# A change to a kernel

A Trainium2 kernel in raw Bass. Each change is traced through the code before it is run; then its result is given, and at the end why.

## The inputs

From the reference program:

~~~python
kernel_name = 'mk_prb_d1_jaxref_r8_938b06'
~~~

The reference program's inputs, by name, type and shape:

~~~text
L0_attn_x: float32 [16, 256, 128]
L0_attn_ln1_w: float32 [128]
L0_attn_ln1_b: float32 [128]
L0_attn_Wqk: float32 [32, 128]
L0_attn_bqk: float32 [32]
L0_attn_Wv: float32 [256, 128]
L0_attn_bv: float32 [256]
L0_attn_Wg: float32 [256, 128]
L0_attn_bg: float32 [256]
L0_attn_Wo: float32 [128, 256]
L0_attn_bo: float32 [128]
L0_attn_ln2_w: float32 [128]
L0_attn_ln2_b: float32 [128]
L0_attn_gamma: float32 [4, 32]
L0_attn_beta: float32 [4, 32]
L0_attn_pos_emb: float32 [65]
L0_ffn_W_r: float32 [128, 128]
L0_ffn_W_k: float32 [128, 128]
L0_ffn_W_v: float32 [128, 128]
L0_ffn_mu_r: float32 [128]
L0_ffn_mu_k: float32 [128]
~~~

## The kernel

This version passes the check below. Parts that the changes do not touch are left out, as marked.

~~~python
from contextlib import ExitStack
import concourse.bass as bass
from concourse import mybir
# ... lines 4 to 9 stand in the diff
D = 128
QK = 32
E = 256
EC = E // P
GROUP = 64
UNIT = 512
NB = UNIT // SEQ
NT = UNIT // P
MAX_REL = 32
EPS = 1e-5
W_QK, W_V, W_G, W_O, W_R, W_K, W_F = 0, 64, 320, 576, 832, 960, 1088
W_ALL = 1216
V_LN1W, V_LN1B, V_MUR, V_MUK, V_BG, V_BQK, V_HEADS = 0, 1, 2, 3, 4, 6, 7
V_ALL = 11
C_ID, C_ROPE, C_HEADEYE, C_MASK, C_SEL, C_SPLIT = 0, 128, 384, 416, 544, 672
C_ALL = 675
def block_kernel(nc, x, weights, vectors, bv, bo, ln2_w, ln2_b, pos_emb, consts, out):
    tokens = x.shape[0] * x.shape[1]
    units = tokens // UNIT
    assert x.shape[1] == SEQ and tokens % UNIT == 0 and units % 2 == 0 and units >= 4
    x_units = x.rearrange("(u b) (t p) d -> u p (b t) d", b=NB, p=P)
    out_units = out.rearrange("(u b) (t p) d -> u p (b t) d", b=NB, p=P)
    scratch = nc.dram_tensor("bias_rows", (GROUP, P), F32, kind="Internal").ap()
    with ExitStack() as ctx:
        def sb(name, shape, dt=F32):
            return ctx.enter_context(nc.sbuf_tensor(name, shape, dt))
        def sem(name):
            return ctx.enter_context(nc.semaphore(name))
        w = sb("w", [P, W_ALL])
        vec = sb("vec", [P, V_ALL])
        cst = sb("cst", [P, C_ALL])
        brow = sb("brow", [P, E + D])
        bhi = sb("bhi", [P, E + D], BF16)
        bmid = sb("bmid", [P, E + D], BF16)
        brest = sb("brest", [P, E + D])
        brest2 = sb("brest2", [P, E + D])
        bsum = sb("bsum", [P, E + D])
        bsum2 = sb("bsum2", [P, E + D])
        bv3 = sb("bv3", [P, 2, E], BF16)
        bo3 = sb("bo3", [P, NT, D], BF16)
        ones = sb("ones", [P, P], BF16)
        ln2w = sb("ln2w", [P, D])
        ln2b = sb("ln2b", [P, D])
        pos = sb("pos", [2 * MAX_REL + 1, 1])
        posb = sb("posb", [2 * MAX_REL + 1, GROUP])
# ... lines 55 to 77 stand in the diff
        kr = sb("kr", [P, UNIT])
        kact = sb("kact", [P, UNIT])
        rt = sb("rt", [P, UNIT])
        ffn = sb("ffn", [P, UNIT])
        xb = sb("xb", [P, NT, D])
# ... lines 83 to 96 stand in the diff
        mv2 = sb("mv2", [P, NT, 2])
        var3 = sb("var3", [P, NT])
        rstd3 = sb("rstd3", [P, NT])
        o1 = sb("o1", [P, NT, D])
        Y = sb("Y", [P, NT, D])
# ... lines 102 to 113 stand in the diff
        biasrow_stored, bias_loaded = sem("biasrow_stored"), sem("bias_loaded")
        x_loaded = [sem(f"x_loaded{p}") for p in range(2)]
# ... lines 116 to 151 stand in the diff
        def _(sp):
# ... lines 153 to 169 stand in the diff
                sp.dma_start(out_units[u], Y[:]).then_inc(y_stored, 16)
            slot(0, 0, True)
            with sp.Fori(0, units // 2 - 2) as j:
                slot(j, 1, True)
                slot(j + 1, 0, True)
            slot(units // 2 - 2, 1, True)
            slot(units // 2 - 1, 0, False)
            slot(units // 2 - 1, 1, False)
            sp.wait_ge(y_stored, 16 * units)
# ... lines 179 to 402 stand in the diff
            act.dma_start(vec[:], vectors).then_inc(vec_loaded, 16)
            act.dma_start(pos[:], pos_emb.unsqueeze(1)).then_inc(pos_loaded, 16)
            act.dma_start(brow[:, 0:E], bv.unsqueeze(0).to_broadcast([P, E])).then_inc(brow_loaded, 16)
            act.dma_start(brow[:, E:E + D], bo.unsqueeze(0).to_broadcast([P, D])).then_inc(brow_loaded, 16)
            act.dma_start(ln2w[:], ln2_w.unsqueeze(0).to_broadcast([P, D])).then_inc(ln2_loaded, 16)
# ... lines 408 to 419 stand in the diff
                               ACT.Identity).then_inc(xnT_ready, 1)
            def silu_qk(n):
# ... lines 422 to 458 stand in the diff
                act.activation(kr[:], p_k, ACT.Relu).then_inc(kr_ready, 1)
                act.wait_ge(r_done, u + 1)
# ... lines 461 to 544 stand in the diff
                pe.matmul(p_k, w[:, W_K:W_K + D], xk[:].rearrange("p b n -> p (b n)"),
                          start=True, stop=True).then_inc(k_done, 1)
                if later(u):
                    pe.wait_ge(o1_ready, NT * u)
                for t in range(NT):
                    last = pe.matmul(p_r[:, tile(t)], xr[:].rearrange("p b n -> p (b n)")[:, tile(t)],
                                     w[:, W_R:W_R + D], start=True, stop=True)
# ... lines 552 to 564 stand in the diff
                        pe.matmul(p_att[:, c, tile(t)], v[:, t, c * P:(c + 1) * P], a2[:, t, :],
                                  start=(t == 0), stop=False, skip_group_check=True)
                pe.wait_ge(kact_ready, u + 1)
                for t in range(NT):
                    last = pe.matmul(p_ffn[:, tile(t)], kact[:, tile(t)], wf[:],
                                     start=True, stop=True)
# ... lines 571 to 594 stand in the diff
                          start=True, stop=False, skip_group_check=True)
                pe.wait_ge(gated_ready, EC * (u + 1))
                for t in range(NT):
                    for c in range(EC):
                        last = pe.matmul(p_o[:, tile(t)], gated[:, c, tile(t)],
                                         w[:, W_O + c * D:W_O + (c + 1) * D], start=False,
                                         stop=(c == EC - 1), skip_group_check=True)
                last.then_inc(o_done, 1)
# ... lines 603 to 608 stand in the diff
    half = QK // 2
    c = np.zeros((P, C_ALL), np.float32)
    c[:, C_ID:C_ID + P] = np.eye(P)
    inv = np.float32(10000.0) ** (-np.arange(half, dtype=np.float32) / np.float32(half))
    angle = np.arange(SEQ, dtype=np.float32)[None, :] * inv.astype(np.float32)[:, None]
    cos, sin = np.cos(angle.astype(np.float64)), np.sin(angle.astype(np.float64))
    table = np.concatenate([cos, cos, -sin, sin])
    c[:, C_ROPE:C_ROPE + SEQ] = np.concatenate([table, table])
    c[:, C_HEADEYE:C_HEADEYE + QK] = np.tile(np.eye(QK), (4, 1))
    block = np.arange(P) // GROUP
    c[:, C_MASK:C_MASK + P] = np.where(block[:, None] == block[None, :], 0.0, -3e38)
    away = np.minimum(np.abs(np.arange(P) - (GROUP - 1)), MAX_REL)
    c[:, C_SEL:C_SEL + P] = np.arange(P)[:, None] == away[None, :]
    c[0:3, C_SPLIT:C_SPLIT + 3] = np.eye(3)
    return c
def kernel(L0_attn_x, L0_attn_ln1_w, L0_attn_ln1_b, L0_attn_Wqk, L0_attn_bqk, L0_attn_Wv, L0_attn_bv,
           L0_attn_Wg, L0_attn_bg, L0_attn_Wo, L0_attn_bo, L0_attn_ln2_w, L0_attn_ln2_b, L0_attn_gamma,
           L0_attn_beta, L0_attn_pos_emb, L0_ffn_W_r, L0_ffn_W_k, L0_ffn_W_v, L0_ffn_mu_r, L0_ffn_mu_k):
    import numpy as np
    import concourse.bacc as bacc
    from concourse.bass_utils import run_bass_kernel_spmd
    x = np.ascontiguousarray(L0_attn_x)
    half = QK // 2
    swap = np.r_[half:QK, 0:half]
# ... lines 633 to 637 left out
    vectors[:, V_LN1W] = L0_attn_ln1_w
    vectors[:, V_LN1B] = L0_attn_ln1_b
    vectors[:, V_MUR] = L0_ffn_mu_r
    vectors[:, V_MUK] = L0_ffn_mu_k
    vectors[:, V_BG:V_BG + EC] = np.asarray(L0_attn_bg).reshape(EC, P).T
    bqk, gamma, beta = np.asarray(L0_attn_bqk), np.asarray(L0_attn_gamma), np.asarray(L0_attn_beta)
    vectors[0:2 * QK, V_BQK] = np.concatenate([bqk, bqk[swap]])
# ... lines 645 to 658 left out
~~~

## The check

Each version is built for the chip and then run in the instruction-level simulator with its race detector on. The run must end, and the outputs must be finite and agree with the reference within bounds. A version can fail by a data race, a semaphore race, a deadlock, NaN or inf, wrong values, a read of memory that it has not written, or a refusal by the build. The simulator fills memory that was never written with NaN and refuses most reads of bytes that still belong to an earlier tile.

## Change 1, to the kernel above

~~~diff
--- before.py
+++ after.py
@@ -4,6 +4,7 @@
 ALU = mybir.AluOpType
 ACT = mybir.ActivationFunctionType
 F32 = mybir.dt.float32
+F32R = mybir.dt.float32r
 BF16 = mybir.dt.bfloat16
 P = 128
 SEQ = 256
@@ -55,23 +56,24 @@
         biasrow = sb("biasrow", [GROUP, P])
         bias = sb("bias", [P, P])
         heads = sb("heads", [P, 4 * QK])
-        mhalf = sb("mhalf", [P, NT])
-        eps = sb("eps", [P, NT])
+        mhalf = sb("mhalf", [P, 2, NT])
         wf = sb("wf", [P, D])
+        wn = sb("wn", [P, W_O])
+        whi = sb("whi", [P, W_O], F32R)
+        wlo = sb("wlo", [P, W_O], F32R)
+        ln1b_wide = sb("ln1b_wide", [P, P])
+        pbias = sb("pbias", [P, EC + 1])
         X = [sb(f"X{p}", [P, NT, D]) for p in range(2)]
         st = sb("st", [P, NT, 6])
         mv = sb("mv", [P, NT, 2])
-        var1 = sb("var1", [P, NT])
-        rstd1 = sb("rstd1", [P, NT])
-        var2a = sb("var2a", [P, NT])
-        var2b = sb("var2b", [P, NT])
-        var2 = sb("var2", [P, NT])
-        rstd12a = sb("rstd12a", [P, NT])
-        rstd12 = sb("rstd12", [P, NT])
+        var = sb("var", [P, 2, NT])
+        rstd = sb("rstd", [P, 2, NT])
+        shift1 = sb("shift1", [P, NT])
         xn = sb("xn", [P, NT, D])
         xa = sb("xa", [P, NT, D])
         xnT = sb("xnT", [P, NB, SEQ + 1])
-        xaT = sb("xaT", [P, UNIT])
+        xhi = sb("xhi", [P, UNIT], F32R)
+        xlo = sb("xlo", [P, UNIT], F32R)
         step = sb("step", [P, NB, SEQ])
         xr = sb("xr", [P, NB, SEQ])
         xk = sb("xk", [P, NB, SEQ])
@@ -83,14 +85,13 @@
         rest = sb("rest", [P, UNIT])
         s = sb("s", [2 * QK, UNIT])
         Z = sb("Z", [P, NB, SEQ])
-        q = sb("q", [2 * QK, UNIT])
+        hd = sb("hd", [P, UNIT])
         k = sb("k", [QK, UNIT])
         lk = sb("lk", [P, NT, QK])
         v = sb("v", [P, NT, E])
         g = [sb(f"g{p}", [P, EC, UNIT]) for p in range(2)]
         a1 = sb("a1", [P, NT, P])
         a2 = sb("a2", [P, NT, P])
-        kvT = sb("kvT", [P, NB * EC, QK])
         kv = sb("kv", [2 * QK, NB, E])
         gated = sb("gated", [P, EC, UNIT])
         st2 = sb("st2", [P, NT, 6])
@@ -102,12 +103,13 @@
         ps = ctx.enter_context(nc.psum_tensor("ps", [P, 8, 512], F32))
         ident = cst[:, C_ID:C_ID + P]
         rope = cst[:, C_ROPE:C_ROPE + SEQ]
-        p_lk = p_kvT = p_qk = ps[:, 0, :]
-        p_heads = p_k = p_kv = ps[:, 1, :]
+        p_lk = p_kv = p_qk = ps[:, 0, :]
+        p_heads = p_k = ps[:, 1, :]
         p_r = p_o = ps[:, 2, :]
         p_att = p_v = ps[:, 3:5, :]
         p_scores = p_ffn = ps[:, 5, :]
         p_xn, p_xa = ps[:, 6, :], ps[:, 7, :]
+        p_posrow = ps[0:GROUP, 3, 0:P]
         p_g = ps[:, 6:8, :]
         w_loaded, vec_loaded, cst_loaded = sem("w_loaded"), sem("vec_loaded"), sem("cst_loaded")
         brow_loaded, ln2_loaded, pos_loaded = sem("brow_loaded"), sem("ln2_loaded"), sem("pos_loaded")
@@ -116,36 +118,38 @@
         y_stored = sem("y_stored")
         setup_dve, setup_pe, setup_pool = sem("setup_dve"), sem("setup_pe"), sem("setup_pool")
         split_step = sem("split_step")
-        stats_ready, aggr_ready = sem("stats_ready"), sem("aggr_ready")
-        pool_small = sem("pool_small")
-        rstd1_ready, rstd3_ready = sem("rstd1_ready"), sem("rstd3_ready")
-        xn_ready, xT_done = sem("xn_ready"), sem("xT_done")
-        xaT_ready, xnT_ready = sem("xaT_ready"), sem("xnT_ready")
+        w_split, pbias_done, pbias_ready = sem("w_split"), sem("pbias_done"), sem("pbias_ready")
+        stats_ready, aggr_ready, var_ready = sem("stats_ready"), sem("aggr_ready"), sem("var_ready")
+        rstd_ready, shift1_ready = sem("rstd_ready"), sem("shift1_ready")
+        xa_ready, xn_ready, xT_done = sem("xa_ready"), sem("xn_ready"), sem("xT_done")
+        xhi_ready, xlo_ready, xnT_ready = sem("xhi_ready"), sem("xlo_ready"), sem("xnT_ready")
         step_ready, mix_ready = sem("step_ready"), sem("mix_ready")
         qk_done, s_ready, Z_ready = sem("qk_done"), sem("s_ready"), sem("Z_ready")
         heads_done, lk_done = sem("heads_done"), sem("lk_done")
-        q_ready, lk_ready = sem("q_ready"), sem("lk_ready")
+        heads_ready, lk_ready = sem("heads_ready"), sem("lk_ready")
         g_done, g_ready, v_done, v_ready = sem("g_done"), sem("g_ready"), sem("v_done"), sem("v_ready")
         scores_done, a1_ready, a2_ready = sem("scores_done"), sem("a1_ready"), sem("a2_ready")
         k_done, kr_ready, kact_ready = sem("k_done"), sem("kr_ready"), sem("kact_ready")
         r_done, rt_ready = sem("r_done"), sem("rt_ready")
         ffnv_done, ffn_ready, xb_ready, rest_ready = (
             sem("ffnv_done"), sem("ffn_ready"), sem("xb_ready"), sem("rest_ready"))
-        kvT_done, kvT_ready, kv_done, kv_ready = (
-            sem("kvT_done"), sem("kvT_ready"), sem("kv_done"), sem("kv_ready"))
+        kv_done, kv_ready = sem("kv_done"), sem("kv_ready")
         att_done, gated_ready, o_done = sem("att_done"), sem("gated_ready"), sem("o_done")
-        stats3_ready, aggr3_ready, o1_ready, y_ready = (
-            sem("stats3_ready"), sem("aggr3_ready"), sem("o1_ready"), sem("y_ready"))
+        stats3_ready, aggr3_ready, var3_ready, rstd3_ready, o1_ready, y_ready = (
+            sem("stats3_ready"), sem("aggr3_ready"), sem("var3_ready"), sem("rstd3_ready"),
+            sem("o1_ready"), sem("y_ready"))
         block = ctx.enter_context(nc.Block())
         def later(u):
             return not isinstance(u, int) or u > 0
-        def pipeline(eng, first, slot):
+        def pipeline(eng, first, slot, last=None):
             first()
             slot(0, 0, True)
             with eng.Fori(0, units // 2 - 1) as j:
                 slot(j, 1, True)
                 slot(j + 1, 0, True)
             slot(units // 2 - 1, 1, False)
+            if last:
+                last()
         def following(i, p):
             return (i, 1) if p == 0 else (i + 1, 0)
         @block.sync
@@ -153,17 +157,19 @@
             sp.dma_start(X[0][:], x_units[0]).then_inc(x_loaded[0], 16)
             sp.dma_start(w[:], weights).then_inc(w_loaded, 16)
             sp.dma_start(X[1][:], x_units[1]).then_inc(x_loaded[1], 16)
-            sp.wait_ge(setup_dve, 2)
+            sp.wait_ge(setup_dve, 3)
             sp.dma_start(scratch, biasrow[:]).then_inc(biasrow_stored, 16)
             sp.wait_ge(biasrow_stored, 16)
             skewed = bass.AP(scratch.tensor, GROUP - 1, [[P - 1, GROUP], [1, GROUP]])
-            sp.wait_ge(setup_dve, 3)
+            sp.wait_ge(setup_dve, 4)
             for h in range(P // GROUP):
                 at = slice(h * GROUP, (h + 1) * GROUP)
                 sp.dma_start(bias[at, at], skewed).then_inc(bias_loaded, 16)
             def slot(i, p, load):
                 u = i * 2 + p
                 if load:
+                    sp.wait_ge(xa_ready, u + 1)
+                    sp.wait_ge(xn_ready, u + 1)
                     sp.wait_ge(xb_ready, u + 1)
                     sp.dma_start(X[p][:], x_units[u + 2]).then_inc(x_loaded[p], 16)
                 sp.wait_ge(y_ready, NT * (u + 1))
@@ -179,224 +185,258 @@
         @block.gpsimd
         def _(pool):
             pool.memset(mhalf[:], -0.5).then_inc(setup_pool, 1)
-            pool.memset(eps[:], EPS).then_inc(setup_pool, 1)
             pool.memset(ones[:], 1.0).then_inc(setup_pool, 1)
             for b in range(NB):
                 pool.memset(xnT[:, b, 0:1], 0.0).then_inc(setup_pool, 1)
-            pool.wait_ge(setup_pool, 3 + NB)
+            pool.wait_ge(setup_pool, 2 + NB)
             pool.wait_ge(cst_loaded, 16)
-            def rstds(i, p, n):
-                base = n * 5
-                pool.wait_ge(aggr_ready, NT * (n + 1))
-                pool.tensor_tensor(var1[:], mv[:, :, 1], eps[:], ALU.add).then_inc(pool_small, 1)
-                pool.wait_ge(pool_small, base + 1)
-                if later(n):
+            def rstds(n):
+                pool.wait_ge(var_ready, 2 * (n + 1))
+                if later(n):
+                    pool.wait_ge(xa_ready, n)
                     pool.wait_ge(xn_ready, n)
-                pool.tensor_tensor(rstd1[:], var1[:], mhalf[:], ALU.pow).then_inc(pool_small, 1)
-                pool.wait_ge(pool_small, base + 2)
-                pool.tensor_tensor(var2a[:], rstd1[:], rstd1[:], ALU.mult).then_inc(pool_small, 1)
-                pool.wait_ge(pool_small, base + 3)
-                pool.tensor_tensor(var2b[:], var2a[:], mv[:, :, 1], ALU.mult).then_inc(pool_small, 1)
-                pool.wait_ge(pool_small, base + 4)
-                pool.tensor_tensor(var2[:], var2b[:], eps[:], ALU.add).then_inc(pool_small, 1)
-                pool.wait_ge(pool_small, base + 5)
-                pool.tensor_tensor(rstd12a[:], var2[:], mhalf[:], ALU.pow).then_inc(rstd1_ready, 1)
-                pool.wait_ge(rstd1_ready, 2 * n + 1)
-                pool.tensor_tensor(rstd12[:], rstd12a[:], rstd1[:], ALU.mult).then_inc(rstd1_ready, 1)
-            def rotate(n):
-                pool.wait_ge(s_ready, n + 1)
-                if later(n):
-                    pool.wait_ge(lk_done, n)
+                pool.tensor_tensor(rstd[:], var[:], mhalf[:], ALU.pow).then_inc(rstd_ready, 1)
+            def first():
+                rstds(0)
+            def slot(i, p, more):
+                u = i * 2 + p
+                pool.wait_ge(xnT_ready, u + 1)
+                if later(u):
+                    pool.wait_ge(mix_ready, 2 * u)
+                pool.tensor_tensor(step[:], xnT[:, :, 1:SEQ + 1], xnT[:, :, 0:SEQ],
+                                   ALU.subtract).then_inc(step_ready, 1)
+                if more:
+                    rstds(u + 1)
+                pool.wait_ge(s_ready, u + 1)
+                if later(u):
+                    pool.wait_ge(heads_done, u)
                 pool.tensor_tensor(Z[0:2 * QK, :, :], s[:].rearrange("p (b n) -> p b n", b=NB),
                                    rope[0:2 * QK, :].unsqueeze(1).to_broadcast([2 * QK, NB, SEQ]),
                                    ALU.mult).then_inc(Z_ready, 1)
-            def shift(n):
-                pool.wait_ge(xnT_ready, n + 1)
-                if later(n):
-                    pool.wait_ge(mix_ready, 2 * n)
-                pool.tensor_tensor(step[:], xnT[:, :, 1:SEQ + 1], xnT[:, :, 0:SEQ],
-                                   ALU.subtract).then_inc(step_ready, 1)
-            def first():
-                rstds(0, 0, 0)
-                rotate(0)
-                shift(0)
-            def slot(i, p, more):
-                u = i * 2 + p
-                if more:
-                    rstds(i, p, u + 1)
-                pool.wait_ge(kr_ready, u + 1)
-                if later(u):
-                    pool.wait_ge(ffnv_done, u)
-                pool.tensor_tensor(kact[:], kr[:], kr[:], ALU.mult).then_inc(kact_ready, 1)
                 pool.wait_ge(ln2_loaded, 32)
                 pool.wait_ge(x_loaded[p], 16 * (i + 1))
                 if later(u):
                     pool.wait_ge(rest_ready, u)
                 pool.tensor_tensor(xb[:], X[p][:], ln2b[:].unsqueeze(1).to_broadcast([P, NT, D]),
                                    ALU.add).then_inc(xb_ready, 1)
+                if later(u):
+                    rstd3s(u - 1)
+                pool.wait_ge(kr_ready, u + 1)
+                if later(u):
+                    pool.wait_ge(ffnv_done, u)
+                pool.tensor_tensor(kact[:], kr[:], kr[:], ALU.mult).then_inc(kact_ready, 1)
                 pool.wait_ge(ffn_ready, u + 1)
                 pool.wait_ge(xb_ready, u + 1)
                 if later(u):
                     pool.wait_ge(y_ready, NT * u)
                 pool.tensor_tensor(rest[:], ffn[:], xb[:].rearrange("p t d -> p (t d)"),
                                    ALU.add).then_inc(rest_ready, 1)
-                if more:
-                    rotate(u + 1)
-                    shift(u + 1)
-                pool.wait_ge(aggr3_ready, NT * (u + 1))
-                pool.tensor_tensor(var3[:], mv2[:, :, 1], eps[:], ALU.add).then_inc(rstd3_ready, 1)
-                pool.wait_ge(rstd3_ready, 2 * u + 1)
-                if later(u):
-                    pool.wait_ge(y_ready, NT * u)
-                pool.tensor_tensor(rstd3[:], var3[:], mhalf[:], ALU.pow).then_inc(rstd3_ready, 1)
-            pipeline(pool, first, slot)
+            def rstd3s(n):
+                pool.wait_ge(var3_ready, n + 1)
+                if later(n):
+                    pool.wait_ge(y_ready, NT * n)
+                pool.tensor_tensor(rstd3[:], var3[:], mhalf[:, 0, :], ALU.pow).then_inc(rstd3_ready, 1)
+            def last():
+                rstd3s(units - 1)
+            pipeline(pool, first, slot, last)
         @block.vector
         def _(dve):
             def put(ins, n):
                 ins.then_inc(split_step, 1)
                 dve.wait_ge(split_step, n)
-            def biases():
+            def split_weights():
+                dve.wait_ge(w_loaded, 16)
+                dve.tensor_scalar(wn[:], w[:, 0:W_O], vec[:, V_LN1W:V_LN1W + 1], None, ALU.mult
+                                  ).then_inc(w_split, 1)
+                dve.wait_ge(w_split, 1)
+                dve.tensor_copy(whi[:], wn[:]).then_inc(w_split, 1)
+                dve.wait_ge(w_split, 2)
+                dve.tensor_tensor(wlo[:], wn[:], whi[:].bitcast(F32), ALU.subtract
+                                  ).then_inc(w_split, 1)
+            def column_biases():
+                dve.wait_ge(pbias_done, 1)
+                dve.tensor_tensor(pbias[:], vec[:, V_BG:V_BG + EC + 1], p_scores[:, E:E + EC + 1],
+                                  ALU.add).then_inc(pbias_ready, 1)
+            def row_biases():
                 dve.wait_ge(brow_loaded, 32)
-                put(dve.tensor_copy(bhi[:], brow[:]), 1)
-                put(dve.tensor_tensor(brest[:], brow[:], bhi[:], ALU.subtract), 2)
-                put(dve.tensor_copy(bmid[:], brest[:]), 3)
-                put(dve.tensor_tensor(brest2[:], brest[:], bmid[:], ALU.subtract), 4)
+                put(dve.tensor_tensor(brow[:, 0:E], brow[:, 0:E], p_scores[:, 0:E], ALU.add), 1)
+                put(dve.tensor_copy(bhi[:], brow[:]), 2)
+                put(dve.tensor_tensor(brest[:], brow[:], bhi[:], ALU.subtract), 3)
+                put(dve.tensor_copy(bmid[:], brest[:]), 4)
+                put(dve.tensor_tensor(brest2[:], brest[:], bmid[:], ALU.subtract), 5)
                 split = cst[:, C_SPLIT:C_SPLIT + 3]
-                put(dve.tensor_scalar(bsum[:], bhi[:], split[:, 0:1], None, ALU.mult), 5)
+                put(dve.tensor_scalar(bsum[:], bhi[:], split[:, 0:1], None, ALU.mult), 6)
                 put(dve.scalar_tensor_tensor(out=bsum2[:], in0=bmid[:], scalar=split[:, 1:2],
-                                             in1=bsum[:], op0=ALU.mult, op1=ALU.add), 6)
+                                             in1=bsum[:], op0=ALU.mult, op1=ALU.add), 7)
                 put(dve.scalar_tensor_tensor(out=bsum[:], in0=brest2[:], scalar=split[:, 2:3],
-                                             in1=bsum2[:], op0=ALU.mult, op1=ALU.add), 7)
+                                             in1=bsum2[:], op0=ALU.mult, op1=ALU.add), 8)
                 dve.tensor_copy(bv3[:], bsum[:, 0:E].unsqueeze(1).to_broadcast([P, 2, E])
                                 ).then_inc(setup_dve, 1)
-                dve.wait_ge(w_loaded, 16)
-                dve.tensor_scalar(wf[:], w[:, W_F:W_F + D], 0.5, None, ALU.mult).then_inc(setup_dve, 1)
                 dve.tensor_copy(bo3[:], bsum[:, E:E + D].unsqueeze(1).to_broadcast([P, NT, D])
                                 ).then_inc(setup_dve, 1)
+                dve.tensor_scalar(wf[:], w[:, W_F:W_F + D], 0.5, None, ALU.mult).then_inc(setup_dve, 1)
             def head_matrix():
-                dve.wait_ge(cst_loaded, 16)
-                dve.wait_ge(vec_loaded, 16)
                 for h in range(4):
                     dve.tensor_scalar(heads[:, h * QK:(h + 1) * QK], cst[:, C_HEADEYE:C_HEADEYE + QK],
                                       vec[:, V_HEADS + h:V_HEADS + h + 1], None, ALU.mult
                                       ).then_inc(setup_dve, 1)
                 for b in range(NB):
                     dve.tensor_copy(Z[2 * QK:P, b, :], rope[2 * QK:P, :]).then_inc(setup_dve, 1)
-            def position_bias():
+            def wide_columns():
+                dve.wait_ge(cst_loaded, 16)
+                dve.wait_ge(vec_loaded, 16)
+                dve.tensor_scalar(ln1b_wide[:], cst[:, C_ID:C_ID + P], 0.0,
+                                  vec[:, V_LN1B:V_LN1B + 1], ALU.mult, ALU.add).then_inc(setup_dve, 1)
                 dve.wait_ge(pos_loaded, 16)
                 dve.tensor_scalar(posb[:], cst[0:2 * MAX_REL + 1, C_ID:C_ID + GROUP], 0.0,
                                   pos[:, 0:1], ALU.mult, ALU.add).then_inc(setup_dve, 1)
+            def position_bias():
                 dve.wait_ge(setup_pe, 1)
-                dve.tensor_copy(biasrow[:], p_scores[0:GROUP, 0:P]).then_inc(setup_dve, 1)
+                dve.tensor_copy(biasrow[:], p_posrow).then_inc(setup_dve, 1)
                 dve.tensor_copy(bias[:], cst[:, C_MASK:C_MASK + P]).then_inc(setup_dve, 1)
             def stats(i, p, n):
                 dve.wait_ge(x_loaded[p], 16 * (i + 1))
                 for t in range(NT):
                     dve.bn_stats(st[:, t, :], X[p][:, t, :]).then_inc(stats_ready, 1)
-            def aggregate():
+            def variances(n):
                 for t in range(NT):
                     dve.bn_aggr(mv[:, t, :], st[:, t, :]).then_inc(aggr_ready, 1)
-            def norm(p, n):
-                dve.wait_ge(rstd1_ready, 2 * (n + 1))
+                dve.wait_ge(aggr_ready, NT * (n + 1))
+                dve.tensor_scalar(var[:, 0, :], mv[:, :, 1], EPS, None, ALU.add
+                                  ).then_inc(var_ready, 1)
+                dve.tensor_scalar(var[:, 1, :], mv[:, :, 1], 1.0 + EPS, EPS * EPS, ALU.mult, ALU.add
+                                  ).then_inc(var_ready, 1)
+            def shift(n):
+                dve.wait_ge(rstd_ready, n + 1)
+                if later(n):
+                    dve.wait_ge(xn_ready, n)
+                dve.scalar_tensor_tensor(out=shift1[:], in0=mv[:, :, 0], scalar=-1.0,
+                                         in1=rstd[:, 0, :], op0=ALU.mult, op1=ALU.mult
+                                         ).then_inc(shift1_ready, 1)
+            def norm_twice(p, n):
+                dve.wait_ge(rstd_ready, n + 1)
                 if later(n):
                     dve.wait_ge(xT_done, n)
                 for t in range(NT):
-                    dve.tensor_scalar(xa[:, t, :], X[p][:, t, :], mv[:, t, 0:1], rstd12[:, t:t + 1],
-                                      ALU.subtract, ALU.mult)
-                for t in range(NT):
-                    last = dve.tensor_scalar(xn[:, t, :], X[p][:, t, :], mv[:, t, 0:1],
-                                             rstd1[:, t:t + 1], ALU.subtract, ALU.mult)
-                last.then_inc(xn_ready, 1)
-            def mix(n):
-                dve.wait_ge(step_ready, n + 1)
-                if later(n):
-                    dve.wait_ge(r_done, n)
-                for dst, mu in ((xk, V_MUK), (xr, V_MUR)):
-                    dve.scalar_tensor_tensor(out=dst[:], in0=step[:], scalar=vec[:, mu:mu + 1],
-                                             in1=xnT[:, :, 0:SEQ], op0=ALU.mult, op1=ALU.add
-                                             ).then_inc(mix_ready, 1)
+                    last = dve.tensor_scalar(xa[:, t, :], X[p][:, t, :], mv[:, t, 0:1],
+                                             rstd[:, 1, t:t + 1], ALU.subtract, ALU.mult)
+                last.then_inc(xa_ready, 1)
+            def low_part(n):
+                dve.wait_ge(xhi_ready, n + 1)
+                if later(n):
+                    dve.wait_ge(v_done, 2 * n)
+                dve.tensor_tensor(xlo[:], p_xa, xhi[:].bitcast(F32), ALU.subtract
+                                  ).then_inc(xlo_ready, 1)
+            def mix(dst, mu):
+                dve.scalar_tensor_tensor(out=dst[:], in0=step[:], scalar=vec[:, mu:mu + 1],
+                                         in1=xnT[:, :, 0:SEQ], op0=ALU.mult, op1=ALU.add
+                                         ).then_inc(mix_ready, 1)
             def linear_keys(n):
                 dve.wait_ge(lk_done, n + 1)
                 if later(n):
-                    dve.wait_ge(kvT_done, n)
+                    dve.wait_ge(kv_done, n)
                 dve.tensor_copy(lk[:].rearrange("p t d -> p (t d)"), p_lk[:, 0:NT * QK]
                                 ).then_inc(lk_ready, 1)
+            def gate(p, n):
+                for c in range(EC):
+                    dve.wait_ge(g_ready, EC * n + c + 1)
+                    if later(n):
+                        dve.wait_ge(o_done, n)
+                    dve.wait_ge(att_done, EC * n + c + 1)
+                    dve.tensor_tensor(gated[:, c, :], p_att[:, c, :], g[p][:, c, :], ALU.mult
+                                      ).then_inc(gated_ready, 1)
+            def out_norm(n):
+                dve.wait_ge(o_done, n + 1)
+                for t in range(NT):
+                    dve.bn_stats(st2[:, t, :], p_o[:, t * D:(t + 1) * D]).then_inc(stats3_ready, 1)
+            def out_variances(n):
+                for t in range(NT):
+                    dve.bn_aggr(mv2[:, t, :], st2[:, t, :]).then_inc(aggr3_ready, 1)
+                dve.wait_ge(aggr3_ready, NT * (n + 1))
+                dve.tensor_scalar(var3[:], mv2[:, :, 1], EPS, None, ALU.add).then_inc(var3_ready, 1)
+                for t in range(NT):
+                    dve.scalar_tensor_tensor(out=o1[:, t, :], in0=p_o[:, t * D:(t + 1) * D],
+                                             scalar=mv2[:, t, 0:1], in1=ln2w[:],
+                                             op0=ALU.subtract, op1=ALU.mult).then_inc(o1_ready, 1)
+            def output(n):
+                dve.wait_ge(o1_ready, NT * (n + 1))
+                dve.wait_ge(rest_ready, n + 1)
+                if later(n):
+                    dve.wait_ge(y_stored, 16 * n)
+                dve.wait_ge(rstd3_ready, n + 1)
+                for t in range(NT):
+                    dve.scalar_tensor_tensor(out=Y[:, t, :], in0=o1[:, t, :],
+                                             scalar=rstd3[:, t:t + 1], in1=rest[:, t * D:(t + 1) * D],
+                                             op0=ALU.mult, op1=ALU.add).then_inc(y_ready, 1)
             def first():
                 stats(0, 0, 0)
                 dve.wait_ge(stats_ready, NT)
-                aggregate()
+                variances(0)
+                wide_columns()
+                norm_twice(0, 0)
+                shift(0)
+                split_weights()
+                column_biases()
+                low_part(0)
+                head_matrix()
                 position_bias()
-                head_matrix()
-                biases()
-                norm(0, 0)
-                mix(0)
-                linear_keys(0)
+                row_biases()
             def slot(i, p, more):
                 u = i * 2 + p
                 if more:
                     ni, np_ = following(i, p)
                     stats(ni, np_, u + 1)
+                if later(u):
+                    gate(1 - p, u - 1)
                 if more:
                     dve.wait_ge(stats_ready, NT * (u + 2))
+                if later(u):
+                    dve.wait_ge(r_done, u)
+                dve.wait_ge(step_ready, u + 1)
+                mix(xk, V_MUK)
+                if more:
+                    variances(u + 1)
+                mix(xr, V_MUR)
+                if more:
+                    shift(u + 1)
+                if later(u):
+                    dve.wait_ge(ln2_loaded, 32)
+                    out_norm(u - 1)
+                    dve.wait_ge(stats3_ready, NT * u)
+                linear_keys(u)
+                if later(u):
+                    out_variances(u - 1)
                 dve.wait_ge(bias_loaded, 32)
                 dve.wait_ge(scores_done, u + 1)
                 dve.scalar_tensor_tensor(out=a1[:], in0=p_scores.rearrange("p (t j) -> p t j", t=NT),
                                          scalar=1.0 / GROUP,
                                          in1=bias[:].unsqueeze(1).to_broadcast([P, NT, P]),
                                          op0=ALU.mult, op1=ALU.add).then_inc(a1_ready, 1)
-                if more:
-                    aggregate()
+                if later(u):
+                    dve.wait_ge(att_done, EC * u)
                 dve.wait_ge(a1_ready, u + 1)
-                if later(u):
-                    dve.wait_ge(att_done, 2 * u)
                 dve.scalar_tensor_tensor(out=a2[:], in0=a1[:], scalar=0.0, in1=a1[:],
                                          op0=ALU.max, op1=ALU.mult).then_inc(a2_ready, 1)
-                if more:
-                    norm(np_, u + 1)
-                dve.wait_ge(kvT_done, u + 1)
-                if later(u):
-                    dve.wait_ge(kv_done, u)
-                dve.tensor_copy(kvT[:].rearrange("p c d -> p (c d)"), p_kvT[:, 0:NB * EC * QK]
-                                ).then_inc(kvT_ready, 1)
+                if later(u):
+                    output(u - 1)
+                if more:
+                    norm_twice(np_, u + 1)
+                dve.wait_ge(rt_ready, u + 1)
+                if later(u):
+                    dve.wait_ge(rest_ready, u)
                 dve.wait_ge(ffnv_done, u + 1)
-                dve.wait_ge(rt_ready, u + 1)
-                if later(u):
-                    dve.wait_ge(rest_ready, u)
                 dve.scalar_tensor_tensor(out=ffn[:], in0=rt[:], scalar=1.0, in1=p_ffn,
                                          op0=ALU.add, op1=ALU.mult).then_inc(ffn_ready, 1)
-                for c in range(EC):
-                    dve.wait_ge(att_done, 2 * u + c + 1)
-                    dve.wait_ge(g_ready, EC * u + c + 1)
-                    if later(u):
-                        dve.wait_ge(o_done, u)
-                    dve.tensor_tensor(gated[:, c, :], p_att[:, c, :], g[p][:, c, :], ALU.mult
-                                      ).then_inc(gated_ready, 1)
-                if more:
-                    mix(u + 1)
-                dve.wait_ge(o_done, u + 1)
-                for t in range(NT):
-                    dve.bn_stats(st2[:, t, :], p_o[:, t * D:(t + 1) * D]).then_inc(stats3_ready, 1)
-                dve.wait_ge(stats3_ready, NT * (u + 1))
-                if more:
-                    linear_keys(u + 1)
-                for t in range(NT):
-                    dve.bn_aggr(mv2[:, t, :], st2[:, t, :]).then_inc(aggr3_ready, 1)
-                dve.wait_ge(ln2_loaded, 32)
-                dve.wait_ge(aggr3_ready, NT * (u + 1))
-                for t in range(NT):
-                    dve.scalar_tensor_tensor(out=o1[:, t, :], in0=p_o[:, t * D:(t + 1) * D],
-                                             scalar=mv2[:, t, 0:1], in1=ln2w[:],
-                                             op0=ALU.subtract, op1=ALU.mult).then_inc(o1_ready, 1)
-                dve.wait_ge(rstd3_ready, 2 * (u + 1))
-                dve.wait_ge(rest_ready, u + 1)
-                if later(u):
-                    dve.wait_ge(y_stored, 16 * u)
-                for t in range(NT):
-                    dve.wait_ge(o1_ready, NT * u + t + 1)
-                    dve.scalar_tensor_tensor(out=Y[:, t, :], in0=o1[:, t, :],
-                                             scalar=rstd3[:, t:t + 1], in1=rest[:, t * D:(t + 1) * D],
-                                             op0=ALU.mult, op1=ALU.add).then_inc(y_ready, 1)
-            pipeline(dve, first, slot)
+                if more:
+                    low_part(u + 1)
+            def last():
+                n = units - 1
+                gate(n % 2, n)
+                out_norm(n)
+                dve.wait_ge(stats3_ready, NT * units)
+                out_variances(n)
+                output(n)
+            pipeline(dve, first, slot, last)
         @block.scalar
         def _(act):
             act.dma_start(cst[:], consts).then_inc(cst_loaded, 16)
@@ -408,12 +448,19 @@
             act.dma_start(ln2b[:], ln2_b.unsqueeze(0).to_broadcast([P, D])).then_inc(ln2_loaded, 16)
             def column(c, rows=P):
                 return vec[0:rows, c:c + 1]
+            def norm(p, n):
+                act.wait_ge(shift1_ready, n + 1)
+                if later(n):
+                    act.wait_ge(xT_done, n)
+                for t in range(NT):
+                    last = act.activation(xn[:, t, :], X[p][:, t, :], ACT.Identity,
+                                          bias=shift1[:, t:t + 1], scale=rstd[:, 0, t:t + 1])
+                last.then_inc(xn_ready, 1)
             def transposed(n):
+                if later(n):
+                    act.wait_ge(v_done, 2 * n)
                 act.wait_ge(xT_done, n + 1)
-                if later(n):
-                    act.wait_ge(v_done, n)
-                act.activation(xaT[:], p_xa, ACT.Identity, bias=column(V_LN1B), scale=column(V_LN1W)
-                               ).then_inc(xaT_ready, 1)
+                act.activation(xhi[:], p_xa, ACT.Identity).then_inc(xhi_ready, 1)
                 if later(n):
                     act.wait_ge(mix_ready, 2 * n)
                 act.activation(xnT[:, :, 1:SEQ + 1], p_xn.rearrange("p (b n) -> p b n", b=NB),
@@ -422,37 +469,42 @@
                 act.wait_ge(qk_done, n + 1)
                 if later(n):
                     act.wait_ge(Z_ready, n)
-                act.activation(s[:], p_qk[0:2 * QK, :], ACT.Silu, bias=column(V_BQK, 2 * QK)
+                act.activation(s[:], p_qk[0:2 * QK, :], ACT.Silu, bias=pbias[0:2 * QK, EC:EC + 1]
                                ).then_inc(s_ready, 1)
             def silu_gate(p, n):
                 for c in range(EC):
                     act.wait_ge(g_done, EC * n + c + 1)
                     if c == 0 and later(n) and later(n - 1):
                         act.wait_ge(gated_ready, EC * (n - 1))
-                    act.activation(g[p][:, c, :], p_g[:, c, :], ACT.Silu, bias=column(V_BG + c)
+                    act.activation(g[p][:, c, :], p_g[:, c, :], ACT.Silu, bias=pbias[:, c:c + 1]
                                    ).then_inc(g_ready, 1)
-            def queries_keys(n):
+            def move_heads(n):
                 act.wait_ge(heads_done, n + 1)
                 if later(n):
-                    act.wait_ge(att_done, 2 * n)
-                act.activation(k[:], p_heads[2 * QK:3 * QK, :], ACT.Identity).then_inc(q_ready, 1)
-                act.activation(q[:], p_heads[0:2 * QK, :], ACT.Identity).then_inc(q_ready, 1)
+                    act.wait_ge(att_done, EC * n)
+                act.activation(hd[:], p_heads, ACT.Identity).then_inc(heads_ready, 1)
+                act.activation(k[:], p_heads[2 * QK:3 * QK, :], ACT.Identity).then_inc(heads_ready, 1)
             def silu_values(n):
                 for h in range(2):
-                    act.wait_ge(v_done, n + 1)
+                    act.wait_ge(v_done, 2 * n + h + 1)
                     if later(n):
                         act.wait_ge(att_done, 2 * n)
                     act.activation(v[:, 2 * h:2 * h + 2, :].rearrange("p t e -> p (t e)"),
                                    p_v[:, h, :], ACT.Silu).then_inc(v_ready, 1)
             def first():
-                act.wait_ge(vec_loaded, 16)
+                norm(0, 0)
                 transposed(0)
+                act.wait_ge(pbias_ready, 1)
                 silu_qk(0)
                 silu_gate(0, 0)
-                queries_keys(0)
+                move_heads(0)
                 silu_values(0)
             def slot(i, p, more):
                 u = i * 2 + p
+                if more:
+                    ni, np_ = following(i, p)
+                    act.wait_ge(x_loaded[np_], 16 * (ni + 1))
+                    norm(np_, u + 1)
                 act.wait_ge(k_done, u + 1)
                 if later(u):
                     act.wait_ge(kact_ready, u)
@@ -461,84 +513,106 @@
                 if later(u):
                     act.wait_ge(ffn_ready, u)
                 act.activation(rt[:], p_r, ACT.Tanh, scale=0.5).then_inc(rt_ready, 1)
+                act.wait_ge(kv_done, u + 1)
+                if later(u):
+                    act.wait_ge(att_done, EC * u)
+                for b in range(NB):
+                    act.activation(kv[QK:2 * QK, b, :], p_kv[b * QK:(b + 1) * QK, 0:E],
+                                   ACT.Identity, scale=1.0 / SEQ).then_inc(kv_ready, 1)
                 if more:
                     transposed(u + 1)
-                act.wait_ge(kv_done, u + 1)
-                if later(u):
-                    act.wait_ge(att_done, 2 * u)
-                act.activation(kv[QK:2 * QK, :, :].rearrange("p b e -> p (b e)"), p_kv[0:QK, :],
-                               ACT.Identity, scale=1.0 / SEQ).then_inc(kv_ready, 1)
-                if more:
                     silu_qk(u + 1)
                     silu_gate(1 - p, u + 1)
-                    queries_keys(u + 1)
+                    move_heads(u + 1)
                     silu_values(u + 1)
             pipeline(act, first, slot)
         @block.tensor
         def _(pe):
             pe.wait_ge(cst_loaded, 16)
-            pe.wait_ge(setup_dve, 1)
-            pe.matmul(p_scores[0:GROUP, 0:P], posb[:], cst[0:2 * MAX_REL + 1, C_SEL:C_SEL + P],
+            pe.wait_ge(setup_dve, 2)
+            pe.matmul(p_posrow, posb[:], cst[0:2 * MAX_REL + 1, C_SEL:C_SEL + P],
                       start=True, stop=True).then_inc(setup_pe, 1)
+            def ln1_biases():
+                pe.wait_ge(w_loaded, 16)
+                b = vec[:, V_LN1B:V_LN1B + 1]
+                pe.matmul(p_scores[:, 0:E], ln1b_wide[:], w[:, W_V:W_V + E], start=True, stop=True)
+                for c in range(EC):
+                    pe.matmul(p_scores[:, E + c:E + c + 1], w[:, W_G + c * P:W_G + (c + 1) * P], b,
+                              start=True, stop=True)
+                pe.matmul(p_scores[:, E + EC:E + EC + 1], w[:, W_QK:W_QK + P], b,
+                          start=True, stop=True).then_inc(pbias_done, 1)
             def tile(t):
                 return slice(t * P, (t + 1) * P)
             def transposes(n):
+                if later(n):
+                    pe.wait_ge(g_ready, EC * n)
+                pe.wait_ge(xa_ready, n + 1)
+                for t in range(NT):
+                    pe.transpose(p_xa[:, tile(t)], xa[:, t, :], ident)
                 pe.wait_ge(xn_ready, n + 1)
-                if later(n):
-                    pe.wait_ge(g_ready, EC * n)
-                for t in range(NT):
-                    pe.transpose(p_xa[:, tile(t)], xa[:, t, :], ident)
                 for t in range(NT):
                     last = pe.transpose(p_xn[:, tile(t)], xn[:, t, :], ident)
                 last.then_inc(xT_done, 1)
+            def project(dst, at):
+                pe.matmul(dst, whi[:, at:at + P], xhi[:], start=True, stop=False)
+                pe.matmul(dst, wlo[:, at:at + P], xhi[:], start=False, stop=False)
+                return pe.matmul(dst, whi[:, at:at + P], xlo[:], start=False, stop=True)
             def project_qk(n):
-                pe.wait_ge(xaT_ready, n + 1)
-                if later(n):
-                    pe.wait_ge(kvT_ready, n)
-                pe.matmul(p_qk[0:2 * QK, :], w[:, W_QK:W_QK + 2 * QK], xaT[:], start=True, stop=True
-                          ).then_inc(qk_done, 1)
+                pe.wait_ge(xlo_ready, n + 1)
+                if later(n):
+                    pe.wait_ge(kv_ready, NB * n)
+                project(p_qk, W_QK).then_inc(qk_done, 1)
             def project_gate(n):
                 pe.wait_ge(xnT_ready, n + 1)
                 for c in range(EC):
-                    pe.matmul(p_g[:, c, :], w[:, W_G + c * P:W_G + (c + 1) * P], xaT[:],
-                              start=True, stop=True).then_inc(g_done, 1)
+                    project(p_g[:, c, :], W_G + c * P).then_inc(g_done, 1)
             def rotary_heads(n):
+                if later(n):
+                    pe.wait_ge(kr_ready, n)
                 pe.wait_ge(Z_ready, n + 1)
-                z = Z[:].rearrange("p b n -> p (b n)")
-                if later(n):
-                    pe.wait_ge(kv_ready, n)
-                pe.matmul(p_heads, heads[:], z, start=True, stop=True).then_inc(heads_done, 1)
-                for t in range(NT):
-                    last = pe.matmul(p_lk[:, t * QK:(t + 1) * QK], z[:, tile(t)],
-                                     heads[:, 3 * QK:4 * QK], start=True, stop=True)
-                last.then_inc(lk_done, 1)
+                pe.matmul(p_heads, heads[:], Z[:].rearrange("p b n -> p (b n)"), start=True, stop=True
+                          ).then_inc(heads_done, 1)
             def project_values(n):
                 if later(n):
                     pe.wait_ge(gated_ready, EC * n)
+                wv = slice(W_V, W_V + E)
                 for h in range(2):
                     pe.matmul(p_v[:, h, :], ones[:], bv3[:].rearrange("p a e -> p (a e)"),
                               start=True, stop=False, skip_group_check=True)
                     for t in range(2):
-                        last = pe.matmul(p_v[:, h, t * E:(t + 1) * E], xaT[:, tile(2 * h + t)],
-                                         w[:, W_V:W_V + E], start=False, stop=True,
+                        x = tile(2 * h + t)
+                        dst = p_v[:, h, t * E:(t + 1) * E]
+                        pe.matmul(dst, xhi[:, x], whi[:, wv], start=False, stop=False,
+                                  skip_group_check=True)
+                        pe.matmul(dst, xhi[:, x], wlo[:, wv], start=False, stop=False,
+                                  skip_group_check=True)
+                        last = pe.matmul(dst, xlo[:, x], whi[:, wv], start=False, stop=True,
                                          skip_group_check=True)
-                last.then_inc(v_done, 1)
+                    last.then_inc(v_done, 1)
+            def linear_keys(n):
+                pe.wait_ge(heads_ready, 2 * (n + 1))
+                for t in range(NT):
+                    last = pe.transpose(p_lk[:, t * QK:(t + 1) * QK], hd[3 * QK:P, tile(t)],
+                                        cst[3 * QK:P, C_ID + 3 * QK:C_ID + P])
+                last.then_inc(lk_done, 1)
             def first():
                 transposes(0)
-                pe.wait_ge(w_loaded, 16)
+                ln1_biases()
+                pe.wait_ge(w_split, 3)
                 project_qk(0)
                 project_gate(0)
-                pe.wait_ge(setup_dve, 10 + NB)
-                pe.wait_ge(setup_pool, 3 + NB)
+                pe.wait_ge(setup_dve, 11 + NB)
+                pe.wait_ge(setup_pool, 2 + NB)
                 rotary_heads(0)
                 project_values(0)
+                linear_keys(0)
             def slot(i, p, more):
                 u = i * 2 + p
-                pe.wait_ge(q_ready, 2 * (u + 1))
                 if later(u):
                     pe.wait_ge(ffn_ready, u)
-                for t in range(NT):
-                    last = pe.matmul(p_scores[:, tile(t)], k[0:QK, tile(t)], q[0:QK, tile(t)],
+                pe.wait_ge(heads_ready, 2 * (u + 1))
+                for t in range(NT):
+                    last = pe.matmul(p_scores[:, tile(t)], k[0:QK, tile(t)], hd[0:QK, tile(t)],
                                      start=True, stop=True)
                 last.then_inc(scores_done, 1)
                 pe.wait_ge(mix_ready, 2 * (u + 1))
@@ -552,13 +626,11 @@
                 last.then_inc(r_done, 1)
                 pe.wait_ge(v_ready, 2 * (u + 1))
                 pe.wait_ge(lk_ready, u + 1)
-                for b in range(NB):
-                    for c in range(EC):
-                        at = (b * EC + c) * QK
-                        for t in range(2):
-                            last = pe.matmul(p_kvT[:, at:at + QK], v[:, 2 * b + t, c * P:(c + 1) * P],
-                                             lk[:, 2 * b + t, :], start=(t == 0), stop=(t == 1))
-                last.then_inc(kvT_done, 1)
+                for t in range(2):
+                    for b in range(NB):
+                        last = pe.matmul(p_kv[b * QK:(b + 1) * QK, 0:E], lk[:, 2 * b + t, :],
+                                         v[:, 2 * b + t, :], start=(t == 0), stop=(t == 1))
+                last.then_inc(kv_done, 1)
                 pe.wait_ge(a2_ready, u + 1)
                 for c in range(EC):
                     for t in range(NT):
@@ -571,24 +643,16 @@
                 last.then_inc(ffnv_done, 1)
                 if more:
                     transposes(u + 1)
-                pe.wait_ge(kvT_ready, u + 1)
-                pe.wait_ge(kr_ready, u + 1)
-                for b in range(NB):
-                    for c in range(EC):
-                        last = pe.transpose(p_kv[0:QK, b * E + c * P:b * E + (c + 1) * P],
-                                            kvT[:, b * EC + c, :], ident)
-                last.then_inc(kv_done, 1)
-                if more:
-                    project_qk(u + 1)
-                pe.wait_ge(kv_ready, u + 1)
+                pe.wait_ge(kv_ready, NB * (u + 1))
                 for c in range(EC):
                     for b in range(NB):
                         last = pe.matmul(p_att[:, c, b * SEQ:(b + 1) * SEQ],
                                          kv[QK:2 * QK, b, c * P:(c + 1) * P],
-                                         q[QK:2 * QK, b * SEQ:(b + 1) * SEQ],
+                                         hd[QK:2 * QK, b * SEQ:(b + 1) * SEQ],
                                          start=False, stop=True, skip_group_check=True)
                     last.then_inc(att_done, 1)
                 if more:
+                    project_qk(u + 1)
                     project_gate(u + 1)
                 pe.wait_ge(rt_ready, u + 1)
                 pe.matmul(p_o, ones[:], bo3[:].rearrange("p t d -> p (t d)"),
@@ -603,6 +667,7 @@
                 if more:
                     rotary_heads(u + 1)
                     project_values(u + 1)
+                    linear_keys(u + 1)
             pipeline(pe, first, slot)
 def constants():
     import numpy as np
~~~

### Trace

1. The diff, hunk by hunk.
 - Adds `F32R`.
 - SBUF: `mhalf` becomes [P,2,NT]. New are `wn`, `whi`, `wlo`, `ln1b_wide`, `pbias`, `var`, `rstd`, `shift1`, `xhi`, `xlo` and `hd`. `eps`, `xaT`, `q`, `kvT` and the small variance tiles go.
 - PSUM: `p_kv` moves from bank 1 to bank 0, `p_kvT` goes, and `p_posrow` is placed in bank 3.
 - Semaphores: new splits for weights, biases, xa/xn, hi/lo and variances. `pipeline` gains `last`.
 - SP: the `setup_dve` thresholds become 3 and 4, and the X reload gains two waits.
 - Pool: one pow over both variances, and `rstd3s` delayed by a unit.
 - DVE: new setup order, and the output of unit u-1 runs inside slot u.
 - ACT: does `norm`, the high part, and `kv` in NB pieces.
 - PE: three-term projections, bias matmuls, `kv` produced directly, and keys transposed from `hd`.

2. Bank 0. Question: can `p_lk`, `p_kv` and `p_qk` overwrite one another? `p_lk` is read by DVE before `lk_ready`, and PE has `pe.wait_ge(lk_ready, u + 1)` before writing `p_kv`. ACT reads `p_kv` before `kv_ready`, and `project_qk(n)` has `pe.wait_ge(kv_ready, NB * n)`. For n=1 that is 2, both pieces. `p_lk` is rewritten only after `heads_ready`, which follows `Z_ready` and `s_ready`, so ACT has finished reading `p_qk`. The bank closes.

3. `p_kv` accumulation. The loop issues b=0 and b=1 with start at t=0, then both at t=1. The outputs are partitions 0:32 and 32:64. The Trainium skill's PSUM page makes the zero region a bank by the quadrants written, so the two open groups do not clear each other.

4. `hd` in the key transpose: `hd[3 * QK:P, tile(t)]` is [32,128] at partition 96, and the identity block `cst[96:128, 96:128]` is eye(32), also at 96. The output is [128,32], and four of them fill 128 columns. `move_heads` writes all of `hd` before `heads_ready`, and PE waits for 2(n+1). Its overwrite waits `att_done` EC·n, after scores and the attention products of the previous unit. Legal and ordered.

5. Statistics chain. `variances(u+1)` rewrites `var`. Pool's read for unit u is covered because DVE's `shift(u)` waited `rstd_ready` u+1 first. `rstd` is rewritten after `xa_ready` n and `xn_ready` n; `shift1` after `xn_ready` n. `xa` and `xn` wait `xT_done`. Closed.

6. `xhi` and `xlo`. ACT waits `v_done` 2n; `project_values` gives two increments per unit, so that is the end of unit n-1. DVE reads `p_xa` in bank 7 after `xhi_ready`, while ACT moves to bank 6. `project_gate` waits `xnT_ready`, and `project_qk` ahead of it waits `xlo_ready`. Both banks are free before `p_g` is written.

7. Delayed output, u=1: `gate(0, 0)`, `out_norm(0)`, `linear_keys(1)`, `out_variances(0)`. PE's `p_r` in slot 1 waits `o1_ready` 4, which DVE reaches without needing `p_r` of unit 1. `output(0)` needs `rstd3_ready` 1; Pool's `rstd3s(0)` precedes its wait for `kr_ready` 2 and needs `var3_ready` 1. No cycle. The last unit is done by `last()` on DVE and Pool.

8. Setup start. PE waits `setup_dve` 2. `wide_columns` increments once for `ln1b_wide` (1) and once for `posb` (2), so `p_posrow` and `ln1_biases` have their operands. `p_posrow` sits in bank 3, and `project_values` overwrites it only after `setup_dve` 11 + NB = 13.

9. The total of `setup_dve`, counted in the order of the new `first()` on DVE: `wide_columns` gives 1 and 2; then `norm_twice`, `shift`, `split_weights`, `column_biases` and `low_part` give none; `head_matrix()` gives four for `heads` (3, 4, 5, 6) and NB=2 for `Z` (7, 8); `position_bias()` gives `biasrow` (9) and `bias` (10); `row_biases()` gives `bv3` (11), `bo3` (12) and `wf` (13). PE's threshold of 13 agrees.

10. Question: do SP's thresholds agree with that order? SP does `sp.wait_ge(setup_dve, 3)` and then `sp.dma_start(scratch, biasrow[:])`. By step 9, value 3 is the first `heads` column block, not `biasrow`, which is written at 9. In the old `first()`, `position_bias()` ran ahead of `head_matrix()`, giving posb 1, biasrow 2, bias 3, so the old thresholds 2 and 3 matched. The new 3 and 4 add one for `ln1b_wide`, but `head_matrix()` now stands in front and contributes six more.

11. Does any other line order the store after the write? SP's earlier lines are loads of X and w. No further wait stands between the threshold and the `dma_start`, and nothing SP has waited on depends on `position_bias`. So the DMA's read of `biasrow` and DVE's `dve.tensor_copy(biasrow[:], p_posrow)` are unordered, on the first and only execution.

12. The second threshold has the same trouble. After `biasrow_stored`, `sp.wait_ge(setup_dve, 4)` is met by the second `heads` block, while `bias[:]` is filled with the mask at 10. The DMAs into `bias[at, at]` and the DVE copy both write those bytes unordered. The later `bias_loaded` wait stands in front of `a1` and not of this copy.

13. In time: after value 3 DVE has three more small `heads` blocks, two [64,256] copies and then the `biasrow` copy, while the Trainium skill's DMA page gives roughly 2 µs of fixed DMA cost, most of it completion. The read may therefore land before the write (bytes never written, NaN) or after it. Either way no semaphore orders the pair.

14. Forecast. Steps 2 to 8 close. The unordered `biasrow` store is present on every schedule, with the `bias` overwrite behind it. A detector should report a data race; a read of unwritten bytes is the alternative face of the same fault, dependent on timing.

Verdict before the run: it fails with a data race (chance of passing: 4 in 100).

### Result

The version failed with a data race.

~~~text
RaceCondition: Single-core race (core 0)
READ(biasrow) without proper synchronization with prior op WRITE(biasrow) which is DVE instruction #29, but this READ is only synchronized with DVE instructions through #23. The current op is SDMA packets on HWDGE queue of SP (qSPDynamicHW) engines 0,1,2,3,4,5,6,7,8,9,10,11,12,13,14,15 (#3 on engine 0).
Prior Instruction I-321 : DVE TensorCopy wait:S[setup_pe]>=1 out=[dt.float32@biasrow_set:[[128, 64], [1, 128]]] in=[dt.float32@ps_set+1536:[[4096, 64], [1, 128]]]  update:S[setup_dve]++1
Current Instruction I-56 :  SP DMACopy wait:S[setup_dve]>=3 out=[dt.float32@bias_rows_set:[[128, 64], [1, 128]]] in=[dt.float32@biasrow_set:[[128, 64], [1, 128]]] queue=qSPDynamicHW mode=Copy oob_is_err=True cce_op=AluOpType.bypass single_packet=False ant_dge_precooked=False  update:S[biasrow_stored]+=16
~~~

## Trying a fix

Step 10 found this: the READ(biasrow) is SP's store under `setup_dve` >= 3, the WRITE(biasrow) is DVE #29, synchronized only through #23. Step 12 names the `bias` twin. Calling `position_bias()` before `head_matrix()` supplies both orders, making the counts 3 and 4 true together.

~~~diff
--- before.py
+++ after.py
@@ -379,6 +379,6 @@
                 column_biases()
                 low_part(0)
+                position_bias()
                 head_matrix()
-                position_bias()
                 row_biases()
             def slot(i, p, more):
~~~

After `wide_columns` reaches 2, `biasrow` becomes 3 and the mask copy 4, exactly SP's two thresholds. `heads` and `Z` then end at 10, and `row_biases` at 13, so PE's final wait is unchanged. `setup_pe` needs only count 2, so no cycle appears. The remaining risk is a second fault, hidden so far because the run stopped here, in the new projections, the interleaved `p_kv` groups or the delayed output. Chance of passing: 84 in 100.

The patched version passed the check.

The pass confirms that SP's thresholds 3 and 4 fit the swapped order; the patched version was not run on a chip. The patch cures the fault and keeps all the rest of the change. DVE's wait for `setup_pe` is already met at its new place: `low_part(0)` waits on PE work queued behind the `setup_pe` matmul. The thresholds still rest on call order; with the call order of change 1 kept, raising SP's two waits to 9 and 10 would order both pairs too.

## Why change 1 failed

A wait for a count on a shared semaphore names whichever increment the producer reaches at that count. The rule comes from the message and the Trainium skill's overview: engines run independently and only semaphores order them. In the first kernel `position_bias()` preceded `head_matrix()`, so SP's waits for 2 and 3 were exact. A chip would be exposed too, since the store could send bytes of `biasrow` from before the copy; not run.

The trace in hindsight. The forecast was right. Step 10 decided it, on the count of step 9, and step 11, that no other wait orders the pair, is settled by the same message.

Step 13's timing ("may therefore land before the write") is an estimate that the message does not test.

Step 12's second fault, the DMAs into `bias[at, at]` released at 4 while `bias[:]` is filled at 10, follows from the code but was not reached by the first run. The patched version does not have it: the mask copy is now increment 4.

To carry over. When a change adds, removes or reorders work whose increments share one semaphore, recount every threshold on it from the new program order of the producer; here adding one for one new increment missed the six that had moved in front.
